# Moving the three-way bf16 split of the rotated q/k (ScalarE and GpSimd parts) one pipeline step earlier

A Trainium2 kernel in raw Bass, reviewed for correctness before it was run.

## The reference

~~~python
import numpy as np
import jax
import jax.numpy as jnp
def _softmax(x, axis=-1):
    return jax.nn.softmax(x, axis=axis)
def _gelu(x):
    return jax.nn.gelu(x, approximate=True)
def _silu(x):
    return jax.nn.silu(x)
def _sigmoid(x):
    return jax.nn.sigmoid(x)
def _layernorm(x, axis=-1, eps=1e-05):
    m = jnp.mean(x, axis=axis, keepdims=True)
    v = jnp.var(x, axis=axis, keepdims=True)
    return (x - m) / jnp.sqrt(v + eps)
def _scatter_add(tgt, idx, src, axis=0):
    return tgt.at[idx].add(src)
def _segment_sum(src, seg, n):
    return jax.ops.segment_sum(src, seg, n)
kernel_name = 'mk_seq_postln_d1_jaxref_r8_4a6538'
def setup_inputs(seed: int=0):
    np.random.seed(seed)
    _w = jnp.asarray
    def _L0_attn_setup():
        import jax, jax.numpy as jnp
        import numpy as np
        D_MODEL = 128
        NUM_HEADS = 16
        HEAD_DIM = D_MODEL // NUM_HEADS
        MAX_SEQ_LEN = 256
        def _rope_tables(seq_len, head_dim):
            inv_freq = 1.0 / 10000.0 ** (jnp.arange(0, head_dim, 2, dtype=jnp.float32) / head_dim)
            pos = jnp.arange(seq_len, dtype=jnp.float32)
            freqs = jnp.einsum('i,j->ij', pos, inv_freq)
            return (jnp.cos(freqs), jnp.sin(freqs))
        def _apply_rope(x, cos_half, sin_half):
            x_even = x[..., ::2]
            x_odd = x[..., 1::2]
            rot_even = x_even * cos_half - x_odd * sin_half
            rot_odd = x_even * sin_half + x_odd * cos_half
            return jnp.stack([rot_even, rot_odd], axis=-1).reshape(x.shape)
        key = jax.random.key(seed)
        ks = jax.random.split(key, 9)
        B, S = (2, 256)
        glorot = lambda k: jax.random.normal(k, (D_MODEL, D_MODEL), dtype=jnp.float32) * (1.0 / np.sqrt(D_MODEL))
        return {'x': jax.random.normal(ks[0], (B, S, D_MODEL), dtype=jnp.float32), 'wq': glorot(ks[1]), 'bq': jnp.zeros((D_MODEL,), jnp.float32), 'wk': glorot(ks[2]), 'bk': jnp.zeros((D_MODEL,), jnp.float32), 'wv': glorot(ks[3]), 'bv': jnp.zeros((D_MODEL,), jnp.float32), 'wo': glorot(ks[4]), 'bo': jnp.zeros((D_MODEL,), jnp.float32)}
    _L0_attn_in = _L0_attn_setup()
    def _L0_ffn_setup():
        import jax, jax.numpy as jnp
        import numpy as np
        H = 128
        E = 8
        B, S = (4, 256)
        key = jax.random.key(seed)
        k1, k2, k3, k4 = jax.random.split(key, 4)
        x = jax.random.normal(k1, (B, S, H), dtype=jnp.float32)
        wg = jax.random.normal(k2, (H, E), dtype=jnp.float32) * 0.02
        W = jax.random.normal(k3, (E, H, H), dtype=jnp.float32) * 0.02
        b = jax.random.normal(k4, (E, H), dtype=jnp.float32) * 0.02
        return {'x': x, 'wg': wg, 'W': W, 'b': b}
    _L0_ffn_in = _L0_ffn_setup()
    _d = {'L0_attn_x': _L0_attn_in['x'], 'L0_attn_wq': _L0_attn_in['wq'], 'L0_attn_bq': _L0_attn_in['bq'], 'L0_attn_wk': _L0_attn_in['wk'], 'L0_attn_bk': _L0_attn_in['bk'], 'L0_attn_wv': _L0_attn_in['wv'], 'L0_attn_bv': _L0_attn_in['bv'], 'L0_attn_wo': _L0_attn_in['wo'], 'L0_attn_bo': _L0_attn_in['bo'], 'L0_ffn_wg': _L0_ffn_in['wg'], 'L0_ffn_W': _L0_ffn_in['W'], 'L0_ffn_b': _L0_ffn_in['b']}
    _x0 = _d['L0_attn_x']
    _d['L0_attn_x'] = jax.random.normal(jax.random.fold_in(jax.random.key(seed), 1), (16, 256, 128), dtype=_x0.dtype)
    del _x0
    return _d
def reference(L0_attn_x, L0_attn_wq, L0_attn_bq, L0_attn_wk, L0_attn_bk, L0_attn_wv, L0_attn_bv, L0_attn_wo, L0_attn_bo, L0_ffn_wg, L0_ffn_W, L0_ffn_b):
    def _L0_attn_ref(x, wq, bq, wk, bk, wv, bv, wo, bo):
        import jax, jax.numpy as jnp
        import numpy as np
        D_MODEL = 128
        NUM_HEADS = 16
        HEAD_DIM = D_MODEL // NUM_HEADS
        MAX_SEQ_LEN = 256
        def _rope_tables(seq_len, head_dim):
            inv_freq = 1.0 / 10000.0 ** (jnp.arange(0, head_dim, 2, dtype=jnp.float32) / head_dim)
            pos = jnp.arange(seq_len, dtype=jnp.float32)
            freqs = jnp.einsum('i,j->ij', pos, inv_freq)
            return (jnp.cos(freqs), jnp.sin(freqs))
        def _apply_rope(x, cos_half, sin_half):
            x_even = x[..., ::2]
            x_odd = x[..., 1::2]
            rot_even = x_even * cos_half - x_odd * sin_half
            rot_odd = x_even * sin_half + x_odd * cos_half
            return jnp.stack([rot_even, rot_odd], axis=-1).reshape(x.shape)
        B, S, _ = x.shape
        q = (x @ wq + bq).reshape(B, S, NUM_HEADS, HEAD_DIM)
        k = (x @ wk + bk).reshape(B, S, NUM_HEADS, HEAD_DIM)
        v = (x @ wv + bv).reshape(B, S, NUM_HEADS, HEAD_DIM)
        cos, sin = _rope_tables(S, HEAD_DIM)
        cos = cos[None, :, None, :]
        sin = sin[None, :, None, :]
        q = _apply_rope(q, cos, sin)
        k = _apply_rope(k, cos, sin)
        q = q.transpose(0, 2, 1, 3)
        k = k.transpose(0, 2, 1, 3)
        v = v.transpose(0, 2, 1, 3)
        scores = jnp.einsum('bhqd,bhkd->bhqk', q, k) / jnp.sqrt(jnp.float32(HEAD_DIM))
        causal = jnp.where(jnp.tril(jnp.ones((S, S), jnp.float32)) == 0, -1000000000.0, 0.0)
        scores = scores + causal
        attn = jax.nn.softmax(scores, axis=-1)
        out = jnp.einsum('bhqk,bhkd->bhqd', attn, v)
        out = out.transpose(0, 2, 1, 3).reshape(B, S, D_MODEL)
        return out @ wo + bo
    def _L0_ffn_ref(x, wg, W, b):
        import jax, jax.numpy as jnp
        import numpy as np
        H = 128
        E = 8
        B, S = (4, 256)
        Bb, Ss, Hh = x.shape
        Ee = wg.shape[1]
        T = Bb * Ss
        C = T // Ee
        xt = x.reshape(T, Hh)
        logits = xt @ wg
        probs = jax.nn.softmax(logits, axis=-1)
        idx = jnp.argmax(probs, axis=-1)
        mask = jax.nn.one_hot(idx, Ee, dtype=xt.dtype)
        locations = jnp.cumsum(mask, axis=0) - mask
        mask = mask * (locations < C).astype(xt.dtype)
        gate = jnp.sum(probs * mask, axis=-1)
        loc_s = jnp.sum(locations * mask, axis=-1).astype(jnp.int32)
        loc_oh = jax.nn.one_hot(loc_s, C, dtype=xt.dtype)
        dispatch = mask[:, :, None] * loc_oh[:, None, :]
        combine = gate[:, None, None] * dispatch
        exp_in = jnp.einsum('tec,th->ech', dispatch, xt)
        exp_out = jnp.einsum('ech,efh->ecf', exp_in, W) + b[:, None, :]
        out = jnp.einsum('tec,ecf->tf', combine, exp_out)
        return out.reshape(Bb, Ss, Hh)
    x = L0_attn_x
    x = _layernorm(x + _L0_attn_ref(x, L0_attn_wq, L0_attn_bq, L0_attn_wk, L0_attn_bk, L0_attn_wv, L0_attn_bv, L0_attn_wo, L0_attn_bo), axis=-1)
    x = _layernorm(x + _L0_ffn_ref(x, L0_ffn_wg, L0_ffn_W, L0_ffn_b), axis=-1)
    return x
_drawn_inputs = setup_inputs
def setup_inputs(seed=0):
    import zlib
    import numpy as np
    out = dict(_drawn_inputs(seed))
    spreads = {'L0_attn_bq': (0.0, 0.456),
     'L0_attn_bk': (0.0, 0.573),
     'L0_attn_bv': (0.0, 0.1),
     'L0_attn_bo': (0.0, 0.1)}
    factors = {'L0_ffn_b': 8.0}
    for name, (base, spread) in spreads.items():
        noise = np.random.default_rng([zlib.crc32(name.encode()), seed]).standard_normal(out[name].shape)
        drawn = base * np.exp(spread * noise) if base else spread * noise
        out[name] = jnp.asarray(drawn.astype(out[name].dtype))
    for name, factor in factors.items():
        out[name] = (out[name] * factor).astype(out[name].dtype)
    return out
~~~

## The kernel before

This version passed the check below.

Parts that the change does not touch are left out, as marked.

~~~python
import numpy as np
import concourse.bass as bass
from concourse import mybir
from contextlib import ExitStack
B, S, D = 16, 256, 128
H, HD = 16, 8
E = 8
TOK_TILES = S // 128
CAPACITY = B * S // E
PAIRS, PH = 8, 2
BLK = 64
NBLK = S // BLK
TERMS = 6
Q_PARTS, K_PARTS = ((0, 1, 2), (3, 4), (5,)), ((0, 3, 5), (1, 4), (2,))
SCORE_ROWS = PH * HD * TERMS
MAX_ROWS = 3 * (H // 2)
EPS = 1e-5
NEG = -3.0e9
BIG = float(2.0 ** 100)
SCALE = float(1.0 / np.sqrt(np.float32(HD)))
V_PITCH = 128 + PH * HD
V_ROW = PAIRS * V_PITCH
CHUNKS = [((j,), (2 * h, 2 * h + 1)) for j in range(2) for h in range(4)]
CHUNKS += [((2,), (0, 1, 2, 3)), ((2,), (4, 5, 6, 7)), ((3,), tuple(range(PAIRS)))]
NCH = len(CHUNKS)
B_SLOT, PV_SLOT, SLOTS = 2, 3, NCH + 3
EARLY = 2
CONSTS = {}
# ... lines 29 to 35 left out
NCONST = _layout()
# ... lines 37 to 46 left out
def layer_kernel(nc, x, wq, bq, wk, bk, wv, bv, wo, bo, wg, W, b, const, expert_rows, out):
    f32, fr, bf = mybir.dt.float32, mybir.dt.float32r, mybir.dt.bfloat16
    ALU, ACT, AX = mybir.AluOpType, mybir.ActivationFunctionType, mybir.AxisListType
# ... lines 50 to 52 left out
    plain = nc.dram_tensor("plain_parts", shape, bf, kind="Internal").ap()
    with ExitStack() as ctx:
        def sb(name, shape, dt=f32):
            return ctx.enter_context(nc.sbuf_tensor(name, shape, dt))
        def pb(name, shape):
            return ctx.enter_context(nc.psum_tensor(name, shape, f32))
        def sem(name):
            return ctx.enter_context(nc.semaphore(name))
# ... lines 61 to 72 left out
        PR = 3
# ... lines 74 to 91 left out
        xt_lo = [sb(f"xt_lo{p}", [128, S], fr) for p in range(2)]
        rot = sb("rot", [128, 2, S])
        rot_1, rot_2, rot_3 = (sb(f"rot_{i}", [128, 2, S], bf) for i in (1, 2, 3))
        rot_rest = sb("rot_rest", [128, 2, S])
        v_rows = sb("v_rows", [128, 2, 128])
        q_diag = [sb(f"q_diag{p}", [128, PAIRS, NBLK, PH, BLK], bf) for p in range(2)]
# ... lines 98 to 133 left out
        names += """start_dve start_pool start_act swapped w_split bias_ps bias_done late_dve late_pe""".split()
        names += """xt_ready xh_done xl_done qk_ready roped rot_done""".split()
        names += """rot1_done rest_done rot2_done rot3_done""".split()
        names += """a_ready a_taken widened parted ex_ready maxrows_done v_ready vrows_done v_done""".split()
        names += """b_ready exp_done pv_ready""".split()
# ... lines 139 to 145 left out
        def after(eng, name, t, per=1, k=0):
# ... lines 147 to 151 left out
            eng.wait_ge(s_[name], n)
        def parts_free(eng, a):
            after(eng, "parts_written", a, PARTS_WRITTEN)
        def of_seq(v, t):
# ... lines 156 to 186 left out
        W_LOADED, LATE_LOADED = 7 * 16, 5 * 16
        PARTS_WRITTEN, OPS_LOADED = 2 * TERMS * 16, (1 + PH) * 16
        @block.sync
        def _(sp):
            sp.dma_start(cst[:, :], const).then_inc(s_["tables_loaded"], 16)
            sp.dma_start(x_in[:, :, :], of_seq(x_t, 0)).then_inc(s_["x_loaded"], 16)
            w = s_["w_loaded"]
            for i, a in ((0, wq), (2, wk), (4, wv)):
                sp.dma_start(w_in[:, i, :], a).then_inc(w, 16)
            for i, a in ((0, bq), (2, bk), (4, bv), (5, bo)):
                sp.dma_start(bias_rows[:, i, :], a.rearrange("(o n) -> o n", o=1)).then_inc(w, 16)
            w = s_["late_loaded"]
            sp.dma_start(w_exp[:, :, :], W.rearrange("e f h -> f e h")).then_inc(w, 16)
            sp.dma_start(wo_in[:, :], wo).then_inc(w, 16)
            sp.dma_start(wg_in[:, :], wg).then_inc(w, 16)
            sp.dma_start(b_row[:, :], b.rearrange("(o e) f -> o (e f)", o=1)).then_inc(w, 16)
            sp.dma_start(rows_in[:, :], expert_rows).then_inc(w, 16)
            def step(s, p, half):
                n, a, b, c, d, e = s + 2, s + 1, s, s - 1, s - 2, s - 3
                q = 1 - p
                if has(n) and not is_step(s, -2):
                    after(sp, "xt_ready", n)
                    sp.dma_start(x_in[:, :, :], of_seq(x_t, n)).then_inc(s_["x_loaded"], 16)
                if has(d):
                    after(sp, "xb_done", d)
                    sp.dma_start(x_res[:, :, :], of_seq(x_t, d)).then_inc(s_["res_loaded"], 16)
                if has(a):
                    def write(src, part, done):
                        after(sp, done, a, 1, 1)
                        sp.nop(nofuse=True)
                        for qk, taus in ((0, Q_PARTS[part]), (1, K_PARTS[part])):
                            for tau in taus:
                                sp.dma_start(of_seq(plain, a)[qk, :, :, tau].rearrange("h d g x -> (h d) (g x)"),
                                             src[:, qk, :]).then_inc(s_["parts_written"], 16)
                    write(rot_1, 0, "rot1_done")
                    write(rot_2, 1, "rot2_done")
                    write(rot_3, 2, "rot3_done")
                    after(sp, "parts_written", a, PARTS_WRITTEN, PARTS_WRITTEN)
                    sp.nop(nofuse=True)
                    qp, kp = of_seq(plain, a)[0], of_seq(plain, a)[1]
                    if is_step(s, -1) or is_step(s, 0):
                        sp.wait_ge(s_["start_pool"], 1 + 2 * a)
                    after(sp, "a_ready", a - 2, NCH, NCH)
                    sp.dma_start(k_plain[q][0:SCORE_ROWS, :, :], kp.rearrange("h d t g x -> (h d t) g x"))\
                        .then_inc(s_[f"aops_loaded{q}"], 16)
                    for hl in range(PH):
                        sp.dma_start(diag_rows(q_diag[q], hl), head_rows(qp, hl)).then_inc(s_[f"aops_loaded{q}"], 16)
                if has(b):
                    if is_step(s, 0) or is_step(s, 1):
                        sp.wait_ge(s_["start_pool"], 2 + 2 * b)
                    after(sp, "pv_ready", b - 2, NCH, NCH)
                    sp.nop(nofuse=True)
                    kp, qp = of_seq(plain, b)[1], of_seq(plain, b)[0]
                    sp.dma_start(q_plain[p][0:SCORE_ROWS, :, :], qp.rearrange("h d t g x -> (h d t) g x"))\
                        .then_inc(s_[f"bops_loaded{p}"], 16)
                    for hl in range(PH):
                        sp.dma_start(diag_rows(k_diag[p], hl), head_rows(kp, hl)).then_inc(s_[f"bops_loaded{p}"], 16)
            all_steps(sp, step)
        @block.gpsimd
        def _(pool):
            def inverse_deviation(mv, rs, n, d):
                after(pool, f"mv{n}_done", d, 2, 2)
                pool.nop(nofuse=True)
                pool.tensor_scalar(rs[:, :], mv[:, :, 1], EPS, None, ALU.add).then_inc(s_[f"ve{n}_done"], 1)
                after(pool, f"ve{n}_done", d, 1, 1)
                pool.tensor_tensor(rs[:, :], rs[:, :], minus_half[:, :], ALU.pow).then_inc(s_[f"rs{n}_done"], 1)
            def output(e):
                inverse_deviation(mv2, rs2, 2, e)
                after(pool, "rs2_done", e, 1, 1)
                after(pool, "stored", e, 16)
                pool.nop(nofuse=True)
                for t in range(2):
                    last = pool.tensor_scalar(y_out[:, t, :], z2[:, t, :], mv2[:, t, 0:1], rs2[:, t:t + 1],
                                              ALU.subtract, ALU.mult)
                last.then_inc(s_["out_done"], 1)
                after(pool, "out_done", e, 1, 1)
                pool.nop(nofuse=True)
                pool.dma_start(of_seq(out_t, e), y_out[:, :, :]).then_inc(s_["stored"], 16)
            def words(v):
                return v.bitcast(f32)
            pool.memset(minus_half[:, :], -0.5)
            pool.memset(max_parts[:, :, :], 0.0)
            pool.memset(words(q_diag[0][:, :, :, :, :].rearrange("p g j h r -> p (g j h r)")), 0.0)
            pool.memset(words(k_plain[0][:, :, :].rearrange("p g x -> p (g x)")), 0.0).then_inc(s_["start_pool"], 1)
            pool.memset(route_rows[:, :].bitcast(f32), 0.0)
            pool.memset(words(k_diag[0][:, :, :, :, :].rearrange("p g j h r -> p (g j h r)")), 0.0)
            pool.memset(words(q_plain[0][:, :, :].rearrange("p g x -> p (g x)")), 0.0).then_inc(s_["start_pool"], 1)
            def start_late():
                pool.memset(words(q_diag[1][:, :, :, :, :].rearrange("p g j h r -> p (g j h r)")), 0.0)
                pool.memset(words(k_plain[1][:, :, :].rearrange("p g x -> p (g x)")), 0.0).then_inc(s_["start_pool"], 1)
                pool.memset(seen[:, :], 0.0)
                pool.memset(words(k_diag[1][:, :, :, :, :].rearrange("p g j h r -> p (g j h r)")), 0.0)
                pool.memset(words(q_plain[1][:, :, :].rearrange("p g x -> p (g x)")), 0.0).then_inc(s_["start_pool"], 1)
            def step(s, p, half):
                n, a, b, c, d, e = s + 2, s + 1, s, s - 1, s - 2, s - 3
                if has(a):
                    after(pool, "rot1_done", a, 1, 1)
                    parts_free(pool, a)
                    pool.tensor_tensor(rot_rest[:, :, :], rot[:, :, :], rot_1[:, :, :], ALU.subtract)\
                        .then_inc(s_["rest_done"], 1)
                    after(pool, "rest_done", a, 1, 1)
                    pool.nop(nofuse=True)
                    pool.tensor_copy(rot_2[:, :, :], rot_rest[:, :, :]).then_inc(s_["rot2_done"], 1)
                    after(pool, "rot2_done", a, 1, 1)
                    pool.tensor_tensor(rot_3[:, :, :], rot_rest[:, :, :], rot_2[:, :, :], ALU.subtract)\
                        .then_inc(s_["rot3_done"], 1)
                if has(d):
                    after(pool, "res_loaded", d, 16, 16)
                    after(pool, "z1_done", d)
                    if is_step(s, 2):
                        pool.wait_ge(s_["late_dve"], 4)
                    pool.tensor_tensor(x_bias[:, :, :], x_res[:, :, :],
                                       out_bias[:, :].unsqueeze(1).broadcast_to([128, 2, 128]), ALU.add)\
                        .then_inc(s_["xb_done"], 1)
                    inverse_deviation(mv1, rs1, 1, d)
                if is_step(s, -1):
                    start_late()
                if has(b):
                    after(pool, "vrows_done", b, 1, 1)
                    after(pool, "pv_ready", b - 2, NCH, NCH)
                    if has(d):
                        after(pool, "rs1_done", d, 1, 1)
                    if has(a):
                        after(pool, "rot3_done", a, 1, 1)
                    pool.nop(nofuse=True)
                    for jj in range(2):
                        for hl in range(PH):
                            dst = v_diag[p][BLK * hl:BLK * hl + BLK, jj:NBLK:2, :].rearrange("p t (g c) -> p t g c", c=V_PITCH)
                            src = v_rows[BLK * jj:BLK * jj + BLK, :, :].rearrange("p t (g c) -> p t g c", g=PAIRS)
                            last = pool.tensor_copy(dst[:, :, :, HD * hl:HD * hl + HD], src[:, :, :, HD * hl:HD * hl + HD])
                    last.then_inc(s_["v_done"], 1)
                    after(pool, "v_done", b, 1, 1)
                if has(d):
                    after(pool, "loc_ready", d, 1, 1)
                    for t in range(TOK_TILES):
                        pool.tensor_tensor(seen[:, :], seen[:, :], chosen[:, t, :], ALU.add).then_inc(s_["seen_done"], 1)
                        after(pool, "seen_done", d, 2, t + 1)
                if has(e):
                    output(e)
            all_steps(pool, step)
            output(B - 1)
            pool.wait_ge(s_["stored"], 16 * B)
        @block.scalar
        def _(act):
            def mark_heads(p):
                act.wait_ge(s_["tables_loaded"], 16)
                act.wait_ge(s_["start_pool"], 2 + 2 * p)
                rows = slice(SCORE_ROWS, SCORE_ROWS + MAX_ROWS)
                for g in range(PAIRS):
                    at = PH * (g % 4)
                    last = act.activation(k_diag[p][rows, g, :, :, :],
                                          C("max_sel", rows)[:, at:at + PH].unsqueeze(1).unsqueeze(3)
                                          .broadcast_to([MAX_ROWS, NBLK, PH, BLK]), ACT.Copy)
                last.then_inc(s_["start_act"], 1)
            def copy_pairs(to, at):
                act.activation(to[0:64, :], ps_pv[64 * at:64 * at + 64, 0, :], ACT.Copy)
                return act.activation(to[64:128, :], ps_pv[64 - 64 * at:128 - 64 * at, 1, :], ACT.Copy)
            act.wait_ge(s_["start_dve"], 1)
            act.activation(v_diag[1][:, :, :], zero[:, :].unsqueeze(2).broadcast_to([128, NBLK, V_ROW]), ACT.Copy)\
                .then_inc(s_["start_act"], 1)
            def step(s, p, half):
                n, a, b, c, d = s + 2, s + 1, s, s - 1, s - 2
                for slot in range(SLOTS):
                    k = slot - B_SLOT
                    if has(c) and 0 <= k < NCH:
                        cols = columns_of(CHUNKS[k])
                        after(act, "b_ready", c, NCH, k + 1)
                        after(act, "pv_ready", c, NCH, k + 1 - PR)
                        act.activation(probs[:, k % PR, 0:cols], ps_b[k % 2][:, 0:cols], ACT.Exp, scale=SCALE)\
                            .then_inc(s_["exp_done"], 1)
                    if slot == 0 and has(d):
                        copy_pairs(weighted, 0).then_inc(s_["pv_copied"], 1)
                    if slot == 7 and has(d):
                        after(act, "x1t_ready", d, 1, 1)
                        act.activation(x1t_hi[:, :], ps_n[:, 0:S], ACT.Copy).then_inc(s_["x1h_done"], 1)
                    if slot == 7 and has(n):
                        after(act, "xt_ready", n, 1, 1)
                        after(act, "v_ready", n - 2, 1, 1)
                        act.activation(xt_hi[p][:, :], ps_m[:, 1, 0:S], ACT.Copy).then_inc(s_["xh_done"], 1)
                    if slot == 8 and has(b):
                        after(act, "v_ready", b, 1, 1)
                        after(act, "v_done", b)
                        act.activation(v_rows[:, :, :], ps_m[:, 0, 0:256].rearrange("p (t c) -> p t c", t=2), ACT.Copy)\
                            .then_inc(s_["vrows_done"], 1)
                    if slot == 1 and has(a):
                        after(act, "rot_done", a, 1, 1)
                        parts_free(act, a)
                        act.activation(rot_1[:, :, :], rot[:, :, :], ACT.Copy).then_inc(s_["rot1_done"], 1)
                    if slot == 6 and (is_step(s, -1) or is_step(s, 0)):
                        mark_heads(a)
                    if slot == 11 and has(b):
                        after(act, "ex_ready", b, 1, 1)
                        after(act, "maxrows_loaded", b, 2 * 16)
                        for jj in range(2):
                            last = act.activation(max_rows[:, :].rearrange("m (i jj r) -> m jj i r", i=2, jj=2)[:, jj],
                                                  ps_n[64 * jj:64 * jj + 2 * MAX_ROWS, 0:2 * BLK]
                                                  .rearrange("m (i r) -> m i r", i=2), ACT.Copy)
                        last.then_inc(s_["maxrows_done"], 1)
                        after(act, "maxrows_done", b, 1, 1)
                        after(act, "pv_ready", b - 2, NCH, NCH)
                        for half_at in range(2):
                            act.dma_start(q_plain[p][SCORE_ROWS:SCORE_ROWS + MAX_ROWS, 4 * half_at:4 * half_at + 4, :],
                                          max_rows[MAX_ROWS * half_at:MAX_ROWS * half_at + MAX_ROWS, :].unsqueeze(1)
                                          .broadcast_to([MAX_ROWS, 4, S])).then_inc(s_["maxrows_loaded"], 16)
                    if slot == 13 and has(c):
                        after(act, "pv_ready", c, NCH, NCH)
                        after(act, "normed", c)
                        copy_pairs(sums, 1).then_inc(s_["sums_copied"], 1)
                    if slot == 10 and has(d):
                        after(act, "below_done", d, 1, 1)
                        act.activation(e_gate[:, :, :], below[:, :, :], ACT.Exp).then_inc(s_["egate_done"], 1)
            all_steps(act, step)
        @block.vector
        def _(dve):
            dve.memset(zero[:, :], 0.0).then_inc(s_["start_dve"], 1)
            dve.memset(one[:, :], 1.0)
            dve.memset(v_diag[0][:, :, :], 0.0).then_inc(s_["start_dve"], 1)
            dve.wait_ge(s_["w_loaded"], W_LOADED)
            for i in (0, 2):
                for t, rows in ((w_in, 128), (bias_rows, 1)):
                    src, dst = (t[0:rows, i + o, :].rearrange("p (m two) -> p m two", two=2) for o in (0, 1))
                    dve.tensor_scalar(dst[:, :, 0], src[:, :, 1], -1.0, None, ALU.mult)
                    last = dve.tensor_copy(dst[:, :, 1], src[:, :, 0])
            last.then_inc(s_["swapped"], 1)
            def as_drawn(v):
                return v.rearrange("p (g h d) -> p g h d", g=PAIRS, h=PH)
            def group_last(v):
                return v.rearrange("p (h d g) -> p g h d", g=PAIRS, h=PH)
            dve.wait_ge(s_["swapped"], 1)
            for i in range(4):
                last = dve.tensor_copy(group_last(bias_turned[:, i, :]), as_drawn(bias_rows[:, i, :]))
            last.then_inc(s_["swapped"], 1)
            for i in range(4):
                dve.tensor_copy(group_last(w_hi[:, i, :]), as_drawn(w_in[:, i, :]))
            dve.tensor_copy(w_hi[:, 4, :], w_in[:, 4, :]).then_inc(s_["w_split"], 1)
            dve.wait_ge(s_["w_split"], 1)
            for i in range(4):
                dve.tensor_tensor(group_last(w_lo[:, i, :]), as_drawn(w_in[:, i, :]),
                                  group_last(w_hi[:, i, :].bitcast(f32)), ALU.subtract)
            dve.tensor_tensor(w_lo[:, 4, :], w_in[:, 4, :], w_hi[:, 4, :].bitcast(f32), ALU.subtract)\
                .then_inc(s_["w_split"], 1)
            dve.wait_ge(s_["bias_ps"], 1)
            dve.tensor_copy(bias_cols[:, :], ps_n[:, 0:5]).then_inc(s_["bias_done"], 1)
            dve.wait_ge(s_["bias_done"], 1)
            def start_late():
                dve.tensor_copy(bv_wide[:, :], bias_cols[:, 4:5].broadcast_to([128, 128])).then_inc(s_["late_dve"], 1)
                dve.wait_ge(s_["late_pe"], 1)
                turned_w = ps_m[:, :, :].rearrange("p a (e f) -> p (a e) f", e=4)
                dve.tensor_copy(we_hi[:, :, :], turned_w).then_inc(s_["late_dve"], 1)
                dve.wait_ge(s_["late_dve"], 2)
                dve.tensor_tensor(we_lo[:, :, :], turned_w, we_hi[:, :, :].bitcast(f32), ALU.subtract)\
                    .then_inc(s_["late_dve"], 1)
                dve.wait_ge(s_["late_pe"], 2)
                dve.tensor_copy(out_bias[:, :], ps_n[:, 0:128]).then_inc(s_["late_dve"], 1)
                dve.tensor_copy(ident_bf[:, :], C("ident"))
                dve.tensor_copy(mask_a_bf[:, :], C("mask_a"))
                dve.tensor_copy(mask_b_bf[:, :], C("mask_b"))
                dve.tensor_copy(stacked_bf[:, :], C("stacked"))
                dve.tensor_copy(before_bf[:, :], C("before"))
                dve.memset(ones_bf[:, :], 1.0)
                dve.memset(route[:, :].bitcast(f32), 1.0)
                dve.wait_ge(s_["late_loaded"], LATE_LOADED)
                dve.tensor_copy(wg_parts[:, 0, :], wg_in[:, :])
                dve.wait_ge(s_["start_pool"], 2)
                dve.tensor_copy(route_rows[0:E, :], rows_in[:, :])
                dve.tensor_copy(route_rows[32:33, :], b_row[:, :]).then_inc(s_["late_dve"], 1)
                dve.wait_ge(s_["late_dve"], 5)
                dve.tensor_tensor(route_rows[64:65, :], b_row[:, :], route_rows[32:33, :].bitcast(f32), ALU.subtract)
                dve.tensor_tensor(wg_parts[:, 1, :], wg_in[:, :], wg_parts[:, 0, :].bitcast(f32), ALU.subtract)\
                    .then_inc(s_["late_dve"], 1)
                dve.wait_ge(s_["start_dve"], 2)
                dve.wait_ge(s_["start_act"], 1)
                for p in range(2):
                    wide = v_diag[p][:, :, :].rearrange("p t (g c) -> p t g c", c=V_PITCH)
                    ones_of = C("head_cols").unsqueeze(1).unsqueeze(1).broadcast_to([128, NBLK, 4, PH * HD])
                    dve.tensor_copy(wide[:, :, 0:4, 64:80], ones_of)
                    last = dve.tensor_copy(wide[:, :, 3:7, 80:96], ones_of)
                last.then_inc(s_["late_dve"], 1)
            def norm_stats(z, st, mv, n, d):
                after(dve, f"z{n}_done", d, 1, 1)
                for t in range(2):
                    dve.bn_stats(st[:, t, :], z[:, t, :]).then_inc(s_[f"st{n}_done"], 1)
                for t in range(2):
                    after(dve, f"st{n}_done", d, 2, t + 1)
                    dve.nop(nofuse=True)
                    dve.bn_aggr(mv[:, t, :], st[:, t, :]).then_inc(s_[f"mv{n}_done"], 1)
            def add_experts(e):
                after(dve, "out_done", e)
                for t in range(2):
                    after(dve, "moe_taken", e, 2, t + 1)
                    after(dve, "gk_done", e, 1, 1)
                    last = dve.scalar_tensor_tensor(out=z2[:, t, :], in0=y_sel[:, t, :], scalar=gate_kept[:, t:t + 1],
                                                    in1=x1[:, t, :], op0=ALU.mult, op1=ALU.add)
                last.then_inc(s_["z2_done"], 1)
            def select(d, t):
                after(dve, "moe_ready", d, 2, t + 1)
                dve.tensor_reduce(y_sel[:, t, :], ps_m[:, :, :].rearrange("p a (e f) -> p f (a e)", e=4),
                                  AX.X, ALU.max).then_inc(s_["moe_taken"], 1)
            def step(s, p, half):
                n, a, b, c, d, e = s + 2, s + 1, s, s - 1, s - 2, s - 3
                for slot in range(SLOTS):
                    t, k = maxima_at(slot, a, b)
                    if t is not None:
                        after(dve, "a_ready", t, NCH, k + 1)
# ... lines 491 to 519 left out
                    if slot == 5 and has(d):
                        after(dve, "rs1_done", d, 1, 1)
                        for t in range(2):
                            dve.tensor_scalar(x1[:, t, :], z1[:, t, :], mv1[:, t, 0:1], rs1[:, t:t + 1],
                                              ALU.subtract, ALU.mult).then_inc(s_["x1_done"], 1)
                    if slot == 11 and has(e):
                        norm_stats(z2, st2, mv2, 2, e)
                    if slot == 7 and has(d):
                        after(dve, "x1h_done", d, 1, 1)
                        dve.tensor_tensor(x1t_lo[:, :], ps_n[:, 0:S], x1t_hi[:, :].bitcast(f32), ALU.subtract)\
                            .then_inc(s_["x1l_done"], 1)
                    if slot == 8 and has(n):
                        after(dve, "xh_done", n, 1, 1)
                        dve.tensor_tensor(xt_lo[p][:, :], ps_m[:, 1, 0:S], xt_hi[p][:, :].bitcast(f32), ALU.subtract)\
                            .then_inc(s_["xl_done"], 1)
                    if slot == 9 and has(b):
# ... lines 536 to 543 left out
                        after(dve, "parted", b, 4, 1)
                        dve.tensor_tensor(by_half(max_rest), by_half(max_wide), max_part(0), ALU.subtract)\
                            .then_inc(s_["parted"], 1)
                        after(dve, "parted", b, 4, 2)
                        dve.tensor_copy(max_part(1), by_half(max_rest)).then_inc(s_["parted"], 1)
                        after(dve, "parted", b, 4, 3)
                        dve.tensor_tensor(max_part(2), by_half(max_rest), max_part(1), ALU.subtract)\
                            .then_inc(s_["parted"], 1)
                    if slot == 9 and has(d):
# ... lines 553 to 558 left out
                        dve.tensor_tensor(below[:, :, :], logits[:, :, :], top[:, :].unsqueeze(2).broadcast_to([128, 2, E]),
                                          ALU.subtract).then_inc(s_["below_done"], 1)
                        after(dve, "below_done", d, 1, 1)
                        dve.scalar_tensor_tensor(out=rank[:, :, :], in0=below[:, :, :], scalar=0.0,
# ... lines 563 to 586 left out
                    if slot == 10 and has(n):
# ... lines 588 to 596 left out
                        after(dve, "roped", n, 1, 1)
                        after(dve, "rot3_done", n)
                        dve.tensor_tensor(rot[:, :, :], rot_c[:, :, :], rot_s[:, :, :], ALU.add).then_inc(s_["rot_done"], 1)
                    if slot == 10 and is_step(s, -2):
                        start_late()
# ... lines 602 to 605 left out
        def _(pe):
            pe.wait_ge(s_["swapped"], 2)
            for i in range(5):
                row = bias_turned[0:1, i, :] if i < 4 else bias_rows[0:1, 4, :]
                mm = pe.matmul(ps_n[:, i:i + 1], row, one[0:1, 0:1], start=(i == 0), stop=True,
                               skip_group_check=True)
            mm.then_inc(s_["bias_ps"], 1)
            pe.wait_ge(s_["bias_done"], 1)
            pe.wait_ge(s_["tables_loaded"], 16)
            def start_late():
# ... lines 616 to 620 left out
                pe.wait_ge(s_["late_dve"], 1)
                pe.matmul(ps_n[:, 0:128], bv_wide[:, :], wo_in[:, :], start=True, stop=False)
                pe.matmul(ps_n[:, 0:128], one[0:1, :], bias_rows[0:1, 5, :], start=False, stop=True).then_inc(s_["late_pe"], 1)
                pe.wait_ge(s_["late_dve"], 4)
            def three(out, st, mv, start, stop):
                (sh, sl), (mh, ml) = st, mv
                pe.matmul(out, sh, mh, start=start, stop=False, skip_group_check=True)
                pe.matmul(out, sh, ml, start=False, stop=False, skip_group_check=True)
                return pe.matmul(out, sl, mh, start=False, stop=stop, skip_group_check=True)
            def experts(d, n, t):
                if t == 0:
# ... lines 632 to 637 left out
                for h in range(2):
                    o = ps_m[:, h, :].rearrange("p (e f) -> p e f", e=4)
                    tok = slice(128 * t, 128 * t + 128)
                    three(o, (x1t_hi[:, tok], x1t_lo[:, tok]), (we_hi[:, 4 * h:4 * h + 4, :], we_lo[:, 4 * h:4 * h + 4, :]),
                          True, False)
                    if h == 0:
                        after(pe, "route_done", d, 1, 1)
                    mm = pe.matmul(ps_m[:, h, :], route[:, tok], route_rows[:, 512 * h:512 * h + 512],
                                   start=False, stop=True, skip_group_check=True)
                mm.then_inc(s_["moe_ready"], 1)
            def masks(dst, chunk, rows, at_end):
# ... lines 649 to 651 left out
                rows = rows[:, :].unsqueeze(1).broadcast_to([128, len(groups), BLK])
                return pe.matmul(v, ident_bf[:, :], rows, start=False, stop=True, skip_group_check=True)
            def step(s, p, half):
                n, a, b, c, d = s + 2, s + 1, s, s - 1, s - 2
                q = 1 - p
                for slot in range(SLOTS):
                    k = slot - B_SLOT
                    if has(c) and 0 <= k < NCH:
# ... lines 660 to 665 left out
                        for i, (j, g, col) in enumerate(parts_of(CHUNKS[k])):
                            pe.matmul(ps_b[k % 2][:, col:col + width(j)], diag_block(k_diag[q], g, j),
                                      q_plain[q][:, g, BLK * j:S], start=(i == 0), stop=False, skip_group_check=True)
                        masks(ps_b[k % 2], CHUNKS[k], mask_b_bf, False).then_inc(s_["b_ready"], 1)
                    t, k = maxima_at(slot, a, b)
                    if t is not None:
# ... lines 672 to 675 left out
                        for i, (j, g, col) in enumerate(parts_of(CHUNKS[k])):
                            pe.matmul(ps_a[k % 2][:, col:col + width(j)], diag_block(q_diag[at], g, NBLK - 1 - j),
                                      k_plain[at][:, g, 0:width(j)], start=(i == 0), stop=False, skip_group_check=True)
                        masks(ps_a[k % 2], CHUNKS[k], mask_a_bf, True).then_inc(s_["a_ready"], 1)
                    if slot == 13 and has(d):
                        experts(d, n, 1)
                    if slot == 11 and has(b):
# ... lines 683 to 685 left out
                        for i in range(NBLK // 2):
                            mm = pe.matmul(ps_n[:, BLK * i:BLK * i + BLK],
                                           max_parts[:, 2 * i:2 * i + 2, :].rearrange("p i m -> p (i m)"), stacked_bf[:, :],
                                           start=(i == 0), stop=True, skip_group_check=True)
                        mm.then_inc(s_["ex_ready"], 1)
                    if slot == 12 and has(d):
                        experts(d, n, 0)
                    k = slot - PV_SLOT
                    if has(c) and 0 <= k < NCH:
# ... lines 695 to 698 left out
                        for j, g, col in parts_of(CHUNKS[k]):
                            mm = pe.matmul(ps_pv[:, g // 4, BLK * j:S], v_diag[q][:, j, 128 * g:128 * g + 128],
                                           probs[:, k % PR, col:col + width(j)], start=(j == 0 and g == 0),
                                           stop=(k == NCH - 1), skip_group_check=True)
                        mm.then_inc(s_["pv_ready"], 1)
                    if slot == 4 and has(d):
                        after(pe, "normed", d, 1, 1)
                        after(pe, "maxrows_done", b)
                        for t in range(2):
                            mm = pe.matmul(ps_n[:, 128 * t:128 * t + 128], attn[:, 128 * t:128 * t + 128], wo_in[:, :],
                                           start=(t == 0), stop=True, skip_group_check=True)
                        mm.then_inc(s_["y_ready"], 1)
                    if slot == 7 and has(d):
# ... lines 712 to 743 left out
                    if slot == 8 and has(d):
                        after(pe, "x1l_done", d, 1, 1)
                        for t in range(2):
                            for i, xa in enumerate((x1t_hi, x1t_lo)):
                                mm = pe.matmul(ps_log[:, t], xa[:, 128 * t:128 * t + 128], wg_parts[:, :, :],
                                               start=(t == 0 and i == 0), stop=(i == 1), skip_group_check=True)
                        mm.then_inc(s_["logits_ready"], 1)
                    if slot == 10 and has(d):
                        after(pe, "chosen_done", d, 1, 1)
                        after(pe, "seen_done", d, 2)
                        pe.matmul(ps_loc, before_bf[:, :], chosen[:, :, :], start=True, stop=False, skip_group_check=True)
                        pe.matmul(ps_loc, ones_bf[:, :], seen[:, :].unsqueeze(1).broadcast_to([128, 2, E]),
                                  start=False, stop=False, skip_group_check=True)
                        pe.matmul(ps_loc[:, 1, :], ones_bf[:, :], chosen[:, 0, :], start=False, stop=True,
                                  skip_group_check=True)
                        for t in range(2):
                            mm = pe.transpose(ps_route[:, 128 * t:128 * t + 128], chosen_f[:, t, :], C("ident"))
# ... lines 761 to 786 left out
_INS = ['L0_attn_x', 'L0_attn_wq', 'L0_attn_bq', 'L0_attn_wk', 'L0_attn_bk', 'L0_attn_wv', 'L0_attn_bv', 'L0_attn_wo',
        'L0_attn_bo', 'L0_ffn_wg', 'L0_ffn_W', 'L0_ffn_b']
def kernel(**inputs):
# ... lines 790 to 800 left out
    for name, a in arrays.items():
        args.append(nc.dram_tensor(name, a.shape, _mybir.dt.from_np(a.dtype), kind="ExternalInput").ap())
    args.append(nc.dram_tensor("out_0_dram", (B, S, D), _mybir.dt.float32, kind="ExternalOutput").ap())
# ... lines 804 to 807 left out
~~~

## The change

The rotated q and k of a sequence are split into three bf16 parts: ScalarE makes `rot_1`, GpSimd makes `rot_rest`, `rot_2` and `rot_3`, and SP writes the parts to DRAM and reloads them as score operands. The change makes the parts in the step where VectorE produces `rot` (sequence `n`), not at the start of the following step (sequence `a`). SP then finds the parts ready when its next step begins, and GpSimd can start that step with the layer-norm and value work. The split is placed late in the step, at ScalarE slot 11 and after the `seen` update on GpSimd.

~~~diff
--- before.py
+++ after.py
@@ -278,19 +278,8 @@
                 pool.memset(words(k_diag[1][:, :, :, :, :].rearrange("p g j h r -> p (g j h r)")), 0.0)
                 pool.memset(words(q_plain[1][:, :, :].rearrange("p g x -> p (g x)")), 0.0).then_inc(s_["start_pool"], 1)
             def step(s, p, half):
                 n, a, b, c, d, e = s + 2, s + 1, s, s - 1, s - 2, s - 3
-                if has(a):
-                    after(pool, "rot1_done", a, 1, 1)
-                    parts_free(pool, a)
-                    pool.tensor_tensor(rot_rest[:, :, :], rot[:, :, :], rot_1[:, :, :], ALU.subtract)\
-                        .then_inc(s_["rest_done"], 1)
-                    after(pool, "rest_done", a, 1, 1)
-                    pool.nop(nofuse=True)
-                    pool.tensor_copy(rot_2[:, :, :], rot_rest[:, :, :]).then_inc(s_["rot2_done"], 1)
-                    after(pool, "rot2_done", a, 1, 1)
-                    pool.tensor_tensor(rot_3[:, :, :], rot_rest[:, :, :], rot_2[:, :, :], ALU.subtract)\
-                        .then_inc(s_["rot3_done"], 1)
                 if has(d):
                     after(pool, "res_loaded", d, 16, 16)
                     after(pool, "z1_done", d)
                     if is_step(s, 2):
@@ -305,10 +294,8 @@
                     after(pool, "vrows_done", b, 1, 1)
                     after(pool, "pv_ready", b - 2, NCH, NCH)
                     if has(d):
                         after(pool, "rs1_done", d, 1, 1)
-                    if has(a):
-                        after(pool, "rot3_done", a, 1, 1)
                     pool.nop(nofuse=True)
                     for jj in range(2):
                         for hl in range(PH):
                             dst = v_diag[p][BLK * hl:BLK * hl + BLK, jj:NBLK:2, :].rearrange("p t (g c) -> p t g c", c=V_PITCH)
@@ -320,8 +307,19 @@
                     after(pool, "loc_ready", d, 1, 1)
                     for t in range(TOK_TILES):
                         pool.tensor_tensor(seen[:, :], seen[:, :], chosen[:, t, :], ALU.add).then_inc(s_["seen_done"], 1)
                         after(pool, "seen_done", d, 2, t + 1)
+                if has(n):
+                    after(pool, "rot1_done", n, 1, 1)
+                    parts_free(pool, n)
+                    pool.tensor_tensor(rot_rest[:, :, :], rot[:, :, :], rot_1[:, :, :], ALU.subtract)\
+                        .then_inc(s_["rest_done"], 1)
+                    after(pool, "rest_done", n, 1, 1)
+                    pool.nop(nofuse=True)
+                    pool.tensor_copy(rot_2[:, :, :], rot_rest[:, :, :]).then_inc(s_["rot2_done"], 1)
+                    after(pool, "rot2_done", n, 1, 1)
+                    pool.tensor_tensor(rot_3[:, :, :], rot_rest[:, :, :], rot_2[:, :, :], ALU.subtract)\
+                        .then_inc(s_["rot3_done"], 1)
                 if has(e):
                     output(e)
             all_steps(pool, step)
             output(B - 1)
@@ -367,12 +365,8 @@
                         after(act, "v_ready", b, 1, 1)
                         after(act, "v_done", b)
                         act.activation(v_rows[:, :, :], ps_m[:, 0, 0:256].rearrange("p (t c) -> p t c", t=2), ACT.Copy)\
                             .then_inc(s_["vrows_done"], 1)
-                    if slot == 1 and has(a):
-                        after(act, "rot_done", a, 1, 1)
-                        parts_free(act, a)
-                        act.activation(rot_1[:, :, :], rot[:, :, :], ACT.Copy).then_inc(s_["rot1_done"], 1)
                     if slot == 6 and (is_step(s, -1) or is_step(s, 0)):
                         mark_heads(a)
                     if slot == 11 and has(b):
                         after(act, "ex_ready", b, 1, 1)
@@ -391,8 +385,12 @@
                     if slot == 13 and has(c):
                         after(act, "pv_ready", c, NCH, NCH)
                         after(act, "normed", c)
                         copy_pairs(sums, 1).then_inc(s_["sums_copied"], 1)
+                    if slot == 11 and has(n):
+                        after(act, "rot_done", n, 1, 1)
+                        parts_free(act, n)
+                        act.activation(rot_1[:, :, :], rot[:, :, :], ACT.Copy).then_inc(s_["rot1_done"], 1)
                     if slot == 10 and has(d):
                         after(act, "below_done", d, 1, 1)
                         act.activation(e_gate[:, :, :], below[:, :, :], ACT.Exp).then_inc(s_["egate_done"], 1)
             all_steps(act, step)
~~~

## The check

The check is the build for the chip, then a run in the instruction-level simulator with its race detector on. The run must end, and the outputs must be finite and agree with the reference within bounds. The ways it can end:

A. it passes
B. a data race: two accesses to the same memory (SBUF, PSUM or DRAM) that nothing orders, a PSUM bank conflict among them
C. a semaphore race: a wait that different increments can meet, or an increment or clear that is not ordered with a wait and can change what the wait sees
D. deadlock or hang: instructions wait on each other for ever, whether the build finds the cycle, the simulator stops, or the run times out
E. NaN or inf turns up in an output or on the way
F. wrong values: finite, but they differ from the reference by more than the check allows
G. a read of memory that was never written or still holds another tile's data, or an access out of bounds
H. the build refuses the kernel: no space, an operand or instruction that the hardware rules do not allow, or a check of the builder such as low-precision accumulation
I. the chip stops the program with an error

## The review, before the run

The arithmetic is untouched. What moves is when the split runs and which sequence index its waits carry. The risks are buffer reuse in flight, a cycle of waits, and a dropped wait. `after` is read as waiting for `per*t + k`.

**`rot`.** VectorE writes it at slot 10 for `n`, after `after(dve, "rot3_done", n)`, so GpSimd has finished sequence n-1. ScalarE reads it after `after(act, "rot_done", n, 1, 1)`. GpSimd reads it after `rot1_done`. Safe.

**`rot_1`.** Its readers are GpSimd's subtract and SP's DMAs. The next write waits on `parts_free(act, n)`, that is `parts_written >= 192*n`. Each sequence issues 6 + 6 = 12 DMAs of 16, which is 192, so the wait covers all of n-1's writes. SP issues the `rot_2` writes after `rot2_done`, and GpSimd issues that copy after `rest_done`. The subtract's read is therefore covered too.

**`rot_rest`, `rot_2`, `rot_3`.** GpSimd rewrites them after `parts_free(pool, n)`. That includes the DMA of the previous `rot_3`, which SP issued after `rot3_done`. This also closes the same-engine hazard. The Trainium skill's GPSIMD reference says consecutive Pool instructions are not a barrier between cores, so this path matters.

**Dropped wait.** `after(pool, "rot3_done", a, 1, 1)` stood before the `v_diag` copies. Those copies touch only `v_rows` and `v_diag[p]`. The remaining consumers of `rot3_done`, SP and VectorE, wait on it themselves. No visible line uses `v_done` as proof that the split ended.

**Cycle through SP.** ScalarE at step s, slot 11 needs SP's writes of `a` in the same step. Before them SP waits on `xt_ready >= n`, `xb_done >= d`, and `rot1/2/3_done >= a+1`. All of these are now met in step s-1. SP's tail waits from step s-1 are `a_ready` for sequence s-2 and `pv_ready` for s-3, both older. No cycle.

**Cycle through VectorE and PE.** ScalarE slot 11 now waits on VectorE slot 10. VectorE up to there needs ScalarE slots 7 and 10 at latest. It also needs PE's q/k product, which must precede `experts(d, n, 0)` at PE slot 12 because they appear to share `ps_m`. PE's PV work up to slot 12 needs exponentials k <= 9. Exponential 9 is issued at ScalarE slot 11 ahead of the moved block. Exponential 10 is needed only by PE slot 13. The part of VectorE slot 10 that is left out should fit this, though it cannot be read.

**Cycle through GpSimd.** In step s it waits for `vrows_done` (ScalarE slot 8), `loc_ready` (PE slot 10), then `rot1_done` (slot 11). `output(e)` comes later. Its `out_done` is first needed by `add_experts` of the next step. `rs1_done` no longer queues behind the split.

**Start and end.**
- At s=-2, sequence 0 has a zero `parts_free` threshold, as before.
- VectorE's `start_late()` follows `rot` and, of GpSimd's work, needs only the initial memsets.
- At s=-1, GpSimd runs `start_late()` before the split of sequence 1. SP's `start_pool >= 3` and ScalarE's `>= 4` belong to step 0.
- The last split is s=13 for sequence 15, and SP writes it at s=14. Counts stay at one `rot1/2/3_done` per sequence.

**Semaphores.** SP waits for the full `192*(a+1)` before going on. The next sequence's writes cannot begin until `rot1_done` advances, which itself needs `parts_written`. No other increments can satisfy a wait early.

**DRAM.** `plain` is indexed by sequence through `of_seq`, so nothing is reused. Operand loads into `k_plain[q]` and `q_diag[q]` keep their `a_ready` guard.

**Shapes, dtypes, numerics, PSUM.** The moved instructions are identical and touch no PSUM.

The place that deserves the least trust is the ScalarE block at slot 11. It puts waits on VectorE and SP into the exponential stream, and some of the producers' code is not shown.

Chances: A 0.86, B 0.04, C 0.02, D 0.05, E 0.005, F 0.01, G 0.005, H 0.01, I 0.00.

Forecast: A.

## The result

The version failed with a data race.

~~~text
RaceCondition: Serialization hazard (Pool instruction with Q7 core 4 writing SBUF partitions 64-79 then Pool instruction with Q7 core 0 writing SBUF partitions 64-79): the earlier instruction is Pool instruction #23 and engine Pool is only synchronized with Pool instructions through #22 when the current instruction issues; two Q7 cores both reading, or both writing, the same 16 SBUF partitions at the same time can corrupt data and hang the Pool engine (seen on trn2 hardware). Make the Pool engine wait for the earlier instruction's completion before it issues the current one.
Earlier instruction:
I-532 :  PL TensorTensor wait:S[rot2_done]>=2 out=[dt.bfloat16@rot_3_set:[[512, 128], [1, 512]]] in=[dt.float32@rot_rest_set:[[512, 128], [1, 512]], dt.bfloat16@rot_2_set:[[512, 128], [1, 512]]] op=AluOpType.subtract  update:S[rot3_done]++1
Current instruction:
I-536 :  PL TensorCopy out=[dt.float32@v_diag0_set+294920:[[4608, 64], [2304, 2], [144, 8], [1, 8]]] in=[dt.float32@v_rows_set+8:[[256, 64], [16, 16], [1, 8]]] 
~~~

## The repair

A later version passed the same check. Against the failing version:

~~~diff
--- before.py
+++ after.py
@@ -289,18 +289,19 @@
                         .then_inc(s_["xb_done"], 1)
                     inverse_deviation(mv1, rs1, 1, d)
                 if is_step(s, -1):
                     start_late()
                 if has(b):
                     after(pool, "vrows_done", b, 1, 1)
                     after(pool, "pv_ready", b - 2, NCH, NCH)
                     if has(d):
                         after(pool, "rs1_done", d, 1, 1)
+                    after(pool, "rot3_done", b + 1, 1, 1)
                     pool.nop(nofuse=True)
                     for jj in range(2):
                         for hl in range(PH):
                             dst = v_diag[p][BLK * hl:BLK * hl + BLK, jj:NBLK:2, :].rearrange("p t (g c) -> p t g c", c=V_PITCH)
                             src = v_rows[BLK * jj:BLK * jj + BLK, :, :].rearrange("p t (g c) -> p t g c", g=PAIRS)
                             last = pool.tensor_copy(dst[:, :, :, HD * hl:HD * hl + HD], src[:, :, :, HD * hl:HD * hl + HD])
                     last.then_inc(s_["v_done"], 1)
                     after(pool, "v_done", b, 1, 1)
                 if has(d):
~~~

## Why

**The fault.** The change removed two lines in front of the `v_diag` copies on GpSimd: `if has(a):` and `after(pool, "rot3_done", a, 1, 1)`. GpSimd itself increments `rot3_done`, on the `rot_3` subtract. The wait therefore ordered Pool against Pool and protected no byte of `rot_3`.

**The two instructions.** The earlier one waits `S[rot2_done]>=2`. From `after(pool, "rot2_done", n, 1, 1)` this gives n = 1, on the reading that the threshold is t + 1. With n = s + 2, that split now runs at s = -1. It writes `rot_3` over 128 partitions, so Q7 core 4 writes partitions 64-79.

The current one writes `v_diag0_set+294920`. A row of `v_diag0` has 4 * 8 * 144 = 4608 elements, and 294920 = 64 * 4608 + 8. The destination therefore starts at partition 64, column 8, so `hl` = 1. Its source, `v_rows_set+8`, starts at partition 0, so `jj` = 0. It is the second of the four copies: source partitions 0-63, destination 64-127. The message gives its writes to 64-79 to core 0.

**The order of events.**
- At s = -1, b = -1, so there are no copies. Pool runs `start_late()` and ends the step with the split of sequence 1.
- The last Pool wait on its own work is `rot2_done`, which fits "only synchronized with Pool instructions through #22". `rot_3` is #23.
- At s = 0, d = -2, so neither `inverse_deviation` nor the `rs1_done` wait runs. Pool waits for `vrows_done`, which ScalarE increments and which says nothing about `rot_3`. It then issues the copies.
- The first copy stays in partitions 0-63 and is not reported. The second sends core 0 into partitions 64-79, where core 4 may still be writing `rot_3`.

The bytes differ (`rot_3` against `v_diag0`). The hazard is two cores writing the same 16 partitions.

In the version before, the split ran earlier in the same step and the `rot3_done` wait closed it. Step 1 has the same shape, since d = -1 there. From step 2 the `rs1_done` wait follows a later Pool instruction and probably covers the split; no run shows that.

**The repair.** Its one line, `after(pool, "rot3_done", b + 1, 1, 1)`, removes the fault. At the copies of step s = b, for b up to 14, the last split issued is that of sequence (s - 1) + 2 = b + 1, so the threshold names exactly that subtract. For b = 0 it is `rot3_done` >= 2. Up to b = 14 Pool issued the awaited increment earlier in its own stream, so the wait cannot deadlock there.

It is a cure and does not merely silence the check: the copies are not issued until every core's share of `rot_3` is complete.

The repair leaves the moved GpSimd split, the ScalarE block at slot 11 and the change from `a` to `n` in their waits as they were. With the wait back that version passed, so those lines needed no change, although the moved split holds the earlier instruction of the reported pair.

**Not settled.**
- For b = 15 the repair names sequence 16, which has no split. The body of `after` is left out; since the run ended, the helper evidently handles this.
- How the checker assigns cores in a copy that moves partitions is not stated. The four copies run without waits between them in both passing versions, which fits counting cores from the start of the instruction.

## On a chip

It can do harm where the two instructions overlap: the tool message says that two Q7 cores writing the same 16 partitions at once can corrupt data and hang the Pool engine, "seen on trn2 hardware". The Trainium skill's GPSIMD Engine Reference supports that an overlap is possible, since a core starts its share of the next Pool instruction while other cores may still be writing the last one's output. Here Pool also waits for `vrows_done` in between, so an overlap needs `rot_3` to be still in flight when that arrives; nothing orders the two, and no timing was measured. The harm itself rests on the message; the kernel was not run on a chip.

## The review in hindsight

The step that went wrong is "**Dropped wait.**", with the sentence "Those copies touch only `v_rows` and `v_diag[p]`." It assumed that a Pool-to-Pool wait matters only where two instructions share bytes. It then looked for other users of `rot3_done` and `v_done` and, finding none that relied on the deleted wait, let the deletion pass. One paragraph earlier the review had cited the rule that Pool instructions are no barrier between cores, but applied it only to the `rot_*` buffers.

Three things in the code pointed the other way. `rot3_done` is incremented by Pool, and Pool waited for it before copies that never read `rot_3`, so the wait was most likely there to let Pool finish. Beside it stands the same kind of wait, `after(pool, "rs1_done", d, 1, 1)`, and after the copies `after(pool, "v_done", b, 1, 1)`: the group is fenced on both sides. The copies also move partitions: `dst` starts at `BLK * hl` and `src` at `BLK * jj`.

Tracing s = 0, where `has(d)` is false, would then have shown the `rot_3` subtract possibly still in flight, with no wait for its completion behind it. That two writes to different bytes of the same partitions count as a hazard is stated only in the tool message. The code's fences still gave reason to doubt the deletion.

The checks of `parts_free`, `rot` and the cycles of waits agree with the repaired version's pass.

## What to carry to other kernels

When a change deletes a wait that an engine makes on its own increments, do not clear it by comparing buffers. On GpSimd, eight cores run apart, and a copy whose destination does not start at partition 0 can put one core into partitions that another core is still writing, even at other bytes.
